# A change to a kernel

A Trainium2 kernel in Tile for eight cores. Each change is traced through the code before it is run; then its result is given, and at the end why.

## The inputs

From the reference program:

~~~python
kernel_name = 'mk_adj_preln_d4_adj_r2_0491ed'
~~~

The reference program's inputs, by name, type and shape, before any split over the cores:

~~~text
x: bfloat16 [64, 128, 128]
adj: bfloat16 [64, 128, 128]
L0_gnn_W: bfloat16 [128, 128]
L0_gnn_b: bfloat16 [128]
L1_gnn_W1: bfloat16 [128, 64]
L1_gnn_b1: bfloat16 [128]
L1_gnn_W2: bfloat16 [128, 128]
L1_gnn_b2: bfloat16 [128]
L1_gnn_Wa: bfloat16 [128, 128]
L1_gnn_Wd1: bfloat16 [128, 128]
L1_gnn_bd1: bfloat16 [128]
L1_gnn_Wd2: bfloat16 [128, 128]
L1_gnn_bd2: bfloat16 [128]
L2_gnn_W1: bfloat16 [128, 128]
L2_gnn_b1: bfloat16 [128]
L2_gnn_W2: bfloat16 [128, 128]
L2_gnn_b2: bfloat16 [128]
L2_gnn_W_ih: bfloat16 [384, 128]
L2_gnn_W_hh: bfloat16 [384, 128]
L2_gnn_b_ih: bfloat16 [384]
L2_gnn_b_hh: bfloat16 [384]
L3_gnn_W: bfloat16 [256, 128]
L3_gnn_b: bfloat16 [128]
~~~

## The kernel

This version passes the check below.

~~~python
import math
import numpy as np
import concourse.bass as bass
import concourse.tile as tile
from concourse import mybir
BF = mybir.dt.bfloat16
F32 = mybir.dt.float32
ALU = mybir.AluOpType
ACTF = mybir.ActivationFunctionType
AX = mybir.AxisListType
G = 8
HG = 4
N = 128
CAPS = [128] * 6 + [122, 112, 98, 82, 64, 48, 36, 26, 18, 18, 8, 8] + [4] * 8
OFFS = [sum(CAPS[:k]) for k in range(len(CAPS) + 1)]
S = OFFS[-1]
CH = [(0, 4), (4, 8), (8, len(CAPS))]
LN2 = math.log(2.0)
def input_shard_spec():
    sh = (("core_a", "core_b", "hbm"), None, None)
    return {"x": sh, "adj": sh}
def runs_of_equal_caps(k0, k1):
    k = k0
    while k < k1:
        e = k
        while e < k1 and CAPS[e] == CAPS[k]:
            e += 1
        yield k, e
        k = e
def kernel(tc, ins, outs):
    nc = tc.nc
    out = outs[0]
    from contextlib import ExitStack
    with tc.block(schedule_with_timeline_sim=True), ExitStack() as es:
        cp = es.enter_context(tc.sbuf_pool(name="const", bufs=1))
        sp = es.enter_context(tc.sbuf_pool(name="main", bufs=1))
        wp = es.enter_context(tc.sbuf_pool(name="work", bufs=2))
        wl = es.enter_context(tc.sbuf_pool(name="loop", bufs=3))
        pc = es.enter_context(tc.psum_pool(name="pc", bufs=1))
        cur = [0]
        def view(t, shape):
            flat = t[:, 0, :] if len(t.shape) == 3 else t[:, :]
            n = int(np.prod(shape[1:]))
            names = " ".join("abc"[:len(shape) - 1])
            return flat[0:shape[0], 0:n].rearrange(f"p ({names}) -> p {names}", **{"abc"[i]: shape[i + 1] for i in range(len(shape) - 1)}) \
                if len(shape) > 2 else flat[0:shape[0], 0:n]
        def wide(dt=F32):
            return pc.tile([N, 2, 512] if dt is F32 else [N, 2, 1024], dt, tag="W", name="pcw", bufs=3)
        def psum(shape, dt=F32, w=False):
            if w or cur[0] == "W":
                return view(wide(dt), shape)
            return view(pc.tile([N, 512] if dt is F32 else [N, 1024], dt, tag=f"c{cur[0]}", name="pcc"), shape)
        def short(n=HG):
            return wp.tile([N, HG, N], BF, tag="short", name="short", bufs=20)[:, 0:n, :]
        last, free_tables = [], []
        def table(ins):
            if last and not free_tables:
                tc.add_manual_dep(ins.ins, last[-1].ins.name,
                                  mybir.DependencyInfo(mybir.DependencyClass.NoSync, mybir.DependencyReason.DATA), reason="table order")
            last.append(ins)
        V, A, P, T = nc.vector, nc.scalar, nc.gpsimd, nc.tensor
        an = [sp.tile([N, HG, N], BF, name=f"an{h}") for h in range(2)]
        xn = [sp.tile([N, HG, N], BF, name=f"xn{h}") for h in range(2)]
        for h in range(2):
            nc.sync.dma_start(out=an[h][:], in_=ins["adj"][h * HG:(h + 1) * HG].rearrange("b i j -> i b j"))
        for h in range(2):
            nc.scalar.dma_start(out=xn[h][:], in_=ins["x"][h * HG:(h + 1) * HG].rearrange("b i j -> i b j"))
        wn = cp.tile([N, 13, N], BF, name="wn")
        w0 = cp.tile([N, N], BF, name="w0")
        br = cp.tile([14, N], BF, name="br")
        w3 = cp.tile([N, 2, N], BF, name="w3")
        def load_bias(nm, row, r):
            nc.gpsimd.dma_start(out=br[row:row + r, :], in_=ins[nm][:].rearrange("(a f) -> a f", a=r))
        iof = cp.tile([N, N], F32, name="iof")
        iop = cp.tile([N, 1], F32, name="iop")
        nc.gpsimd.iota(iof[:], pattern=[[1, N]], base=0, channel_multiplier=0, allow_small_or_imprecise_dtypes=True)
        nc.gpsimd.iota(iop[:], pattern=[[0, 1]], base=0, channel_multiplier=1, allow_small_or_imprecise_dtypes=True)
        nc.sync.dma_start(out=wn[:, 0, 0:64], in_=ins["L1_gnn_W1"][:])
        nc.sync.dma_start(out=wn[:, 1, :], in_=ins["L1_gnn_W2"][:])
        nc.sync.dma_start(out=w0[:], in_=ins["L0_gnn_W"][:])
        for k, nm in enumerate(("L0_gnn_b", "L1_gnn_b1", "L1_gnn_b2", "L1_gnn_bd1", "L1_gnn_bd2", "L2_gnn_b1", "L2_gnn_b2")):
            load_bias(nm, k, 1)
        load_bias("L2_gnn_b_ih", 7, 3)
        load_bias("L2_gnn_b_hh", 10, 3)
        load_bias("L3_gnn_b", 13, 1)
        for k, nm in enumerate(("L1_gnn_Wa", "L1_gnn_Wd1", "L1_gnn_Wd2", "L2_gnn_W1", "L2_gnn_W2")):
            nc.sync.dma_start(out=wn[:, 2 + k, :], in_=ins[nm][:])
        nc.sync.dma_start(out=wn[:, 7:10, :], in_=ins["L2_gnn_W_ih"][:].rearrange("(a o) h -> o a h", a=3))
        nc.sync.dma_start(out=wn[:, 10:13, :], in_=ins["L2_gnn_W_hh"][:].rearrange("(a o) h -> o a h", a=3))
        nc.sync.dma_start(out=w3[:], in_=ins["L3_gnn_W"][:].rearrange("(a d) o -> d a o", a=2))
        ident = cp.tile([N, N], BF, name="ident")
        upper = cp.tile([N, N], BF, name="upper")
        ones = cp.tile([N, N], BF, name="ones")
        iob = cp.tile([N, N], BF, name="iob")
        tie = cp.tile([1, HG, N], BF, name="tie")
        tiec = cp.tile([N, 1], F32, name="tiec")
        db = cp.tile([N, 1], F32, name="db")
        mh = cp.tile([N, G], F32, name="mh")
        def constants():
            V.memset(ones[:], 1.0)
            V.memset(mh[:], -0.5)
            V.tensor_copy(out=iob[:], in_=iof[:])
            V.tensor_scalar(out=ident[:], in0=iob[:], scalar1=iop[:], scalar2=None, op0=ALU.is_equal)
            V.tensor_scalar(out=upper[:], in0=iob[:], scalar1=iop[:], scalar2=None, op0=ALU.is_ge)
            for b in range(HG):
                V.tensor_scalar(out=tie[0:1, b, :], in0=iof[0:1, :], scalar1=-1.0 / 256, scalar2=None, op0=ALU.mult)
            V.tensor_scalar(out=tiec[:], in0=iop[:], scalar1=-1.0 / 256, scalar2=None, op0=ALU.mult)
            V.tensor_scalar(out=db[0:64], in0=iop[0:64], scalar1=-math.sqrt(0.5), scalar2=None, op0=ALU.mult)
            V.tensor_scalar(out=db[64:128], in0=iop[64:128], scalar1=64.0, scalar2=-math.sqrt(0.5), op0=ALU.subtract, op1=ALU.mult)
        at, perm, permT, dn, oh, ohe, oha = [], [], [], [], [], [], []
        dks, rks = [], []
        def structure(h):
            w = h == 0
            mn = wp.tile([N, HG, N], BF, name="mn")
            dk = sp.tile([N, HG], F32, name=f"dk{h}")
            dks.append(dk)
            for b in range(HG):
                V.tensor_scalar(out=mn[:, b, :], in0=an[h][:, b, :], scalar1=0.0, scalar2=None, op0=ALU.not_equal, op1=ALU.add,
                                accum_out=dk[:, b:b + 1])
            key = wp.tile([N, HG], F32, name="key")
            V.tensor_scalar(out=key[:], in0=dk[:], scalar1=tiec[:], scalar2=None, op0=ALU.add)
            dkb = wp.tile([N, HG], BF, name="dkb")
            V.tensor_copy(out=dkb[:], in_=dk[:])
            dg = wp.tile([N, HG], F32, name="dg")
            junka = wp.tile([N, N], BF, name="junka")
            for b in range(HG):
                A.activation(out=junka[:], in_=an[h][:, b, :], func=ACTF.Copy, accum_out=dg[:, b:b + 1])
            yield
            pk = psum([N, HG, N], F32, w)
            for b in range(HG):
                T.matmul(pk[:, b, :], lhsT=dkb[:, b:b + 1].broadcast_to([N, N]), rhs=ident[:], start=True, stop=False)
                T.matmul(pk[:, b, :], lhsT=ones[0:1, :], rhs=tie[:, b, :], start=False, stop=True)
            rk = sp.tile([N, HG], F32, name=f"rk{h}")
            rks.append(rk)
            junk = wp.tile([N, N], BF, name="junk")
            pm = sp.tile([N, HG, N], BF, name=f"pm{h}")
            for b in range(HG):
                V.tensor_scalar(out=junk[:], in0=pk[:, b, :], scalar1=key[:, b:b + 1], scalar2=None, op0=ALU.is_gt,
                                op1=ALU.add, accum_out=rk[:, b:b + 1])
                V.tensor_scalar(out=pm[:, b, :], in0=iob[:], scalar1=rk[:, b:b + 1], scalar2=None, op0=ALU.is_equal)
            perm.append(pm)
            dge = wp.tile([N, HG], F32, name="dge")
            P.tensor_scalar(out=dge[:], in0=dg[:], scalar1=1e-8, scalar2=None, op0=ALU.add)
            d = sp.tile([N, HG], F32, name=f"dn{h}")
            P.tensor_tensor(out=d[:], in0=dge[:], in1=mh[:, 0:HG], op=ALU.pow)
            dn.append(d)
            yield
            p2 = psum([N, HG, N], F32, w)
            for b in range(HG):
                T.matmul(p2[:, b, :], lhsT=an[h][:, b, :], rhs=pm[:, b, :], start=True, stop=True)
            ap = wp.tile([N, HG, N], BF, name="ap")
            A.copy(out=ap[:], in_=p2[:])
            ap2 = wp.tile([N, HG, N], BF, name="ap2")
            A.activation(out=ap2[:], in_=p2[:], func=ACTF.Square)
            mp = wp.tile([N, HG, N], BF, name="mp")
            V.tensor_scalar(out=mp[:], in0=ap[:], scalar1=0.0, scalar2=None, op0=ALU.not_equal)
            yield
            pr = psum([N, HG, N], F32, w)
            T.matmul(pr[:], lhsT=upper[:], rhs=mp[:], start=True, stop=True)
            rm = wp.tile([N, HG, N], BF, name="rm")
            V.tensor_tensor(out=rm[:], in0=pr[:], in1=mp[:], op=ALU.mult)
            yield
            o = sp.tile([N, HG, S], BF, name=f"oh{h}")
            oe = sp.tile([N, HG, S], BF, name=f"oe{h}")
            oa = sp.tile([N, HG, S], BF, name=f"oa{h}")
            oh.append(o)
            ohe.append(oe)
            oha.append(oa)
            def times(fac, dst, eng, ka, kb, b0, b1):
                for k0, k1 in runs_of_equal_caps(ka, kb):
                    c, n = CAPS[k0], k1 - k0
                    eng.tensor_tensor(
                        out=dst[:, b0:b1, OFFS[k0]:OFFS[k1]].rearrange("p b (n c) -> p b n c", n=n),
                        in0=o[:, b0:b1, OFFS[k0]:OFFS[k1]].rearrange("p b (n c) -> p b n c", n=n),
                        in1=fac[:, b0:b1, 0:c].unsqueeze(2).broadcast_to([N, b1 - b0, n, c]), op=ALU.mult)
            for k0, k1 in CH:
                for k in range(k0, k1):
                    c = CAPS[k]
                    V.tensor_scalar(out=o[:, :, OFFS[k]:OFFS[k] + c], in0=rm[:, :, 0:c], scalar1=float(k + 1), scalar2=None,
                                    op0=ALU.is_equal)
                times(ap, oe, V, k0, k1, 0, HG)
                yield
                if h == 0 and k0 < CH[2][0]:
                    times(ap2, oa, P, k0, k1, 0, HG)
            p3 = psum([N, HG, N], BF, w)
            for b in range(HG):
                T.transpose(p3[:, b, :], pm[:, b, :], ident[:])
            t = sp.tile([N, HG, N], BF, name=f"pmT{h}")
            A.copy(out=t[:], in_=p3[:])
            permT.append(t)
            yield
            p1 = psum([N, HG, N], BF)
            for b in range(HG):
                T.transpose(p1[:, b, :], an[h][:, b, :], ident[:])
            t = sp.tile([N, HG, N], BF, name=f"at{h}")
            A.copy(out=t[:], in_=p1[:])
            at.append(t)
            yield
            def late():
                for k0, k1 in CH if h else CH[2:]:
                    times(ap2, oa, P, k0, k1, 0, HG)
                    yield
            squares[h] = late
        squares = {}
        def later(h):
            yield from squares[h]()
        wt = cp.tile([N, 13, N], BF, name="wt")
        bc = cp.tile([N, 14], F32, name="bc")
        rs2 = cp.tile([N, 1], F32, name="rs2")
        b2f = cp.tile([N, 1], F32, name="b2f")
        brz = cp.tile([N, 2], F32, name="brz")
        w3c = cp.tile([N, 2, N], BF, name="w3c")
        def weights_first():
            V.tensor_copy(out=wn[:, 0, 64:128], in_=wn[:, 0, 0:64])
            pw = psum([N, 2, N], BF)
            for k in range(2):
                T.transpose(pw[:, k, :], wn[:, k, :], ident[:])
            A.copy(out=wt[:, 0:2, :], in_=pw)
            pb = psum([N, 14], BF)
            T.transpose(pb, br[:], ident[0:14, 0:14])
            V.tensor_copy(out=bc[:], in_=pb)
            V.reduce_sum(out=rs2[:], in_=wn[:, 1, :], axis=AX.X)
            V.tensor_scalar(out=b2f[:], in0=rs2[:], scalar1=-LN2, scalar2=bc[:, 2:3], op0=ALU.mult, op1=ALU.add)
        def weights_rest():
            for k0, k1 in ((2, 7), (7, 13)):
                pw = psum([N, k1 - k0, N], BF)
                for k in range(k0, k1):
                    T.transpose(pw[:, k - k0, :], wn[:, k, :], ident[:])
                A.copy(out=wt[:, k0:k1, :], in_=pw)
            P.tensor_tensor(out=brz[:], in0=bc[:, 7:9], in1=bc[:, 10:12], op=ALU.add)
            P.tensor_tensor(out=w3c[:, 0, :], in0=w3[:, 0, :], in1=w3[:, 1, :], op=ALU.subtract)
            P.tensor_copy(out=w3c[:, 1, :], in_=w3[:, 1, :])
        def sel(k):
            return ident[0:14, k:k + 1].broadcast_to([14, N])
        def bias(out, k, n=HG, start=True):
            T.matmul(out, lhsT=sel(k), rhs=br[:, :].unsqueeze(1).broadcast_to([14, n, N]), start=start, stop=False)
        def stats(src, n):
            st = wp.tile([N, HG, 6], F32, name="st", bufs=4)
            mv = wp.tile([N, HG, 2], F32, name="mv", bufs=4)
            for b in range(n):
                V.bn_stats(out=st[:, b, :], in_=src[:, b, :])
            for b in range(n):
                V.bn_aggr(out=mv[:, b, :], in_=st[:, b, :])
            ve = wp.tile([N, HG], F32, name="ve", bufs=4)
            P.tensor_scalar(out=ve[:, 0:n], in0=mv[:, 0:n, 1], scalar1=1e-5, scalar2=None, op0=ALU.add)
            rs = wp.tile([N, HG], F32, name="rs", bufs=4)
            P.tensor_tensor(out=rs[:, 0:n], in0=ve[:, 0:n], in1=mh[:, 0:n], op=ALU.pow)
            return mv, rs
        def norm(src, n=HG):
            mv, rs = stats(src, n)
            y = short(n)
            for b in range(n):
                V.tensor_scalar(out=y[:, b, :], in0=src[:, b, :], scalar1=mv[:, b, 0:1], scalar2=rs[:, b:b + 1],
                                op0=ALU.subtract, op1=ALU.mult)
            return y
        def to_T(src, n=HG, keep=False):
            p = psum([N, n, N], BF)
            for b in range(n):
                T.transpose(p[:, b, :], src[:, b, :], ident[:])
            t = wp.tile([N, HG, N], BF, name="h2T", bufs=3)[:, 0:n, :] if keep else short(n)
            A.activation(out=t, in_=p[:], func=ACTF.Relu)
            return t
        x1 = []
        def layer0(h):
            dd = short()
            for b in range(HG):
                A.activation(out=dd[:, b, :], in_=ident[:], func=ACTF.Copy, scale=dn[h][:, b:b + 1])
            p = psum([N, HG, N])
            for b in range(HG):
                T.matmul(p[:, b, :], lhsT=an[h][:, b, :], rhs=dd[:, b, :], start=True, stop=True)
            ats = short()
            A.copy(out=ats, in_=p[:])
            yield
            mv, rs = stats(xn[h], HG)
            r2 = wp.tile([N, HG], F32, name="r2")
            P.tensor_tensor(out=r2[:], in0=rs[:], in1=dn[h][:], op=ALU.mult)
            r3 = wp.tile([N, HG], F32, name="r3")
            P.tensor_tensor(out=r3[:], in0=mv[:, :, 0], in1=r2[:], op=ALU.mult)
            nb = wp.tile([N, HG], F32, name="nb")
            P.tensor_scalar(out=nb[:], in0=r3[:], scalar1=-1.0, scalar2=None, op0=ALU.mult)
            hd = short()
            for b in range(HG):
                A.activation(out=hd[:, b, :], in_=xn[h][:, b, :], func=ACTF.Relu, scale=r2[:, b:b + 1], bias=nb[:, b:b + 1])
            yield
            p = psum([N, HG, N])
            for b in range(HG):
                T.matmul(p[:, b, :], lhsT=hd[:, b, :], rhs=ats[:, b, :], start=True, stop=True)
            sT = short()
            A.copy(out=sT, in_=p[:])
            yield
            po = psum([N, HG, N])
            T.matmul(po[:], lhsT=ident[:], rhs=xn[h][:], start=True, stop=False)
            bias(po[:], 0, start=False)
            for b in range(HG):
                T.matmul(po[:, b, :], lhsT=sT[:, b, :], rhs=w0[:], start=False, stop=(b == HG - 1))
            t = sp.tile([N, HG, N], BF, name=f"x1{h}")
            A.copy(out=t[:], in_=po[:])
            x1.append(t)
            yield
        gs = []
        def basis(h):
            for q in range(2):
                g = sp.tile([N, S], BF, name=f"g{h}{q}")
                pk = wp.tile([N, S], BF, name="packed")
                for part in (CH[0:2], CH[2:3]):
                    pe = wide()
                    s0 = OFFS[part[0][0]]
                    for ci, (k0, k1) in enumerate(part):
                        lo, hi = OFFS[k0], OFFS[k1]
                        for u in range(2):
                            T.matmul(pe[64 * u:64 * u + 64, ci, 0:hi - lo], lhsT=ones[:, 0:64], rhs=ohe[h][:, 2 * q + u, lo:hi],
                                     start=True, stop=True)
                    e0 = OFFS[part[-1][1]]
                    flat = pe[:].rearrange("p a c -> p (a c)")[:, 0:e0 - s0]
                    table(A.activation(out=g[:, s0:e0], in_=flat, func=ACTF.Derivative_Erf, bias=db[:], scale=math.sqrt(0.5) * 63.0 / 5.0))
                    if h == 0:
                        A.copy(out=pk[:, s0:e0], in_=flat)
                    else:
                        V.tensor_copy(out=pk[:, s0:e0], in_=flat)
                    yield
                for u in range(2):
                    for v in range(2):
                        nc.sync.dma_start(out=ohe[h][64 * v:64 * v + 64, 2 * q + u, :], in_=pk[64 * u:64 * u + 64, :])
                gs.append(g)
        rfs = []
        def layer1_pre(h):
            y = norm(x1[h])
            yield
            h1T = to_T(y)
            yield
            p = psum([N, HG, N])
            for b in range(HG):
                T.matmul(p[:, b, :], lhsT=h1T[:, b, :], rhs=wt[:, 2, :], start=True, stop=True)
            rf = short()
            A.copy(out=rf[:], in_=p[:])
            rfs.append(rf)
            yield
        def layer1(h):
            rf = rfs[h]
            acc = psum([N, HG, N])
            items = [(q, k0, k1) for q in range(2) for k0, k1 in CH]
            hs, msgs = {}, {}
            for i in range(len(items) + 2):
                if i < len(items):
                    q, k0, k1 = items[i]
                    lo, hi = OFFS[k0], OFFS[k1]
                    w = hi - lo
                    g = gs[2 * h + q]
                    p1 = wide()
                    for u in range(2):
                        T.matmul(p1[:, u, 0:w], lhsT=wt[64 * u:64 * u + 64, 0, :], rhs=g[64 * u:64 * u + 64, lo:hi], start=True, stop=True)
                    hh = wl.tile([N, 2, 512], BF, name="hh")
                    table(A.activation(out=hh[:, :, 0:w], in_=p1[:, :, 0:w], func=ACTF.Softplus, bias=bc[:, 1:2], scale=math.sqrt(math.pi) / 2))
                    p3 = wide()
                    for u in range(2):
                        T.matmul(p3[:, u, 0:w], lhsT=rf[:, 2 * q + u, :], rhs=oha[h][:, 2 * q + u, lo:hi], start=True, stop=True)
                    gg = wl.tile([N, 2, 512], BF, name="gg")
                    if i % 2 == 1:
                        V.tensor_copy(out=gg[:, :, 0:w], in_=p3[:, :, 0:w])
                    else:
                        A.copy(out=gg[:, :, 0:w], in_=p3[:, :, 0:w])
                    hs[i] = (hh, gg)
                if 1 <= i <= len(items):
                    q, k0, k1 = items[i - 1]
                    w = OFFS[k1] - OFFS[k0]
                    hh, gg = hs.pop(i - 1)
                    p2 = wide()
                    for u in range(2):
                        T.matmul(p2[:, u, 0:w], lhsT=wt[:, 1, :], rhs=hh[:, u, 0:w], start=True, stop=True)
                    msg = wl.tile([N, 2, 512], BF, name="msg")
                    V.scalar_tensor_tensor(out=msg[:, :, 0:w], in0=p2[:, :, 0:w], scalar=b2f[:], in1=gg[:, :, 0:w], op0=ALU.add, op1=ALU.mult)
                    msgs[i - 1] = msg
                if i >= 2:
                    q, k0, k1 = items[i - 2]
                    msg = msgs.pop(i - 2)
                    for k in range(k0, k1):
                        c, a = CAPS[k], OFFS[k] - OFFS[k0]
                        T.matmul(acc[:, 2 * q:2 * q + 2, 0:c], lhsT=wt[:, 3, :], rhs=msg[:, :, a:a + c], start=(k == 0),
                                 stop=(k == len(CAPS) - 1))
                    if k1 == len(CAPS):
                        zf = wp.tile([N, 2, N], F32, tag="wide", name="zf", bufs=4)
                        table(A.activation(out=zf[:], in_=acc[:, 2 * q:2 * q + 2, :], func=ACTF.Softplus, bias=bc[:, 3:4], scale=1.0))
                        zT = short(2)
                        V.tensor_scalar(out=zT, in0=zf[:], scalar1=-LN2, scalar2=None, op0=ALU.add)
                        zs[h, q] = zT
                yield
        zs = {}
        x2 = [sp.tile([N, HG, N], BF, name=f"x2{h}") for h in range(2)]
        def layer1_post(h, b0, b1):
            n = b1 - b0
            p = psum([N, n, N])
            for b in range(b0, b1):
                T.matmul(p[:, b - b0, :], lhsT=zs[h, b // 2][:, b % 2, :], rhs=wt[:, 4, :], start=True, stop=True)
            y2 = short(n)
            A.copy(out=y2, in_=p[:])
            yield
            p = psum([N, n, N])
            bias(p[:], 4, n)
            for b in range(n):
                T.matmul(p[:, b, :], lhsT=permT[h][:, b0 + b, :], rhs=y2[:, b, :], start=False, stop=(b == n - 1))
            V.tensor_tensor(out=x2[h][:, b0:b1, :], in0=p[:], in1=x1[h][:, b0:b1, :], op=ALU.add)
            yield
        x3 = [sp.tile([N, HG, N], BF, name=f"x3{h}") for h in range(2)]
        mid = {}
        def layer2a(h, b0, b1):
            n = b1 - b0
            y = norm(x2[h][:, b0:b1, :], n)
            yield
            hT = to_T(y, n, True)
            yield
            p = psum([N, n, N])
            T.matmul(p[:], lhsT=wt[:, 5, :], rhs=hT, start=True, stop=True)
            m1 = short(n)
            A.activation(out=m1, in_=p[:], func=ACTF.Relu, bias=bc[:, 5:6], scale=1.0)
            yield
            p = psum([N, n, N])
            bias(p[:], 6, n)
            for b in range(n):
                T.matmul(p[:, b, :], lhsT=m1[:, b, :], rhs=wt[:, 6, :], start=False, stop=(b == n - 1))
            m2 = short(n)
            V.tensor_scalar(out=m2, in0=p[:], scalar1=0.0, scalar2=None, op0=ALU.max)
            yield
            p = psum([N, n, N])
            for b in range(n):
                T.matmul(p[:, b, :], lhsT=m2[:, b, :], rhs=at[h][:, b0 + b, :], start=True, stop=True)
            mg = wp.tile([N, HG, N], BF, name="mg", bufs=3)[:, 0:n, :]
            V.tensor_scalar(out=mg, in0=p[:], scalar1=0.0, scalar2=None, op0=ALU.max)
            for a in range(b0, b1, 2):
                mid[h, a] = hT[:, a - b0:a - b0 + 2, :], mg[:, a - b0:a - b0 + 2, :]
            yield
        def layer2b(h, b0, b1):
            n = b1 - b0
            hT, mg = mid[h, b0]
            w = psum([N, 2, 2, N])
            T.matmul(w[:, 0], lhsT=wt[:, 10, :], rhs=hT, start=True, stop=False)
            T.matmul(w[:, 0], lhsT=wt[:, 7, :], rhs=mg, start=False, stop=True)
            T.matmul(w[:, 1], lhsT=wt[:, 11, :], rhs=hT, start=True, stop=False)
            T.matmul(w[:, 1], lhsT=wt[:, 8, :], rhs=mg, start=False, stop=True)
            r = short(n)
            table(A.activation(out=r, in_=w[:, 0], func=ACTF.Sigmoid, bias=brz[:, 0:1], scale=1.0))
            z = short(n)
            table(A.activation(out=z, in_=w[:, 1], func=ACTF.Sigmoid, bias=brz[:, 1:2], scale=1.0))
            yield
            w = psum([N, 2, 2, N])
            T.matmul(w[:, 0], lhsT=wt[:, 12, :], rhs=hT, start=True, stop=True)
            T.matmul(w[:, 1], lhsT=wt[:, 9, :], rhs=mg, start=True, stop=False)
            t1 = short(n)
            V.scalar_tensor_tensor(out=t1, in0=w[:, 0], scalar=bc[:, 12:13], in1=r, op0=ALU.add, op1=ALU.mult)
            T.matmul(w[:, 1], lhsT=ident[:], rhs=t1, start=False, stop=True)
            nn = short(n)
            table(A.activation(out=nn, in_=w[:, 1], func=ACTF.Tanh, bias=bc[:, 9:10], scale=1.0))
            yield
            d = short(n)
            V.tensor_tensor(out=d, in0=hT, in1=nn, op=ALU.subtract)
            d2 = short(n)
            V.tensor_tensor(out=d2, in0=d, in1=z, op=ALU.mult)
            p = psum([N, n, N])
            for b in range(n):
                T.matmul(p[:, b, :], lhsT=nn[:, b, :], rhs=ident[:], start=(b == 0), stop=False)
            for b in range(n):
                T.matmul(p[:, b, :], lhsT=d2[:, b, :], rhs=ident[:], start=False, stop=(b == n - 1))
            V.tensor_tensor(out=x3[h][:, b0:b1, :], in0=p[:], in1=x2[h][:, b0:b1, :], op=ALU.add)
            yield
        pqs, mine, every = {}, {}, {}
        def layer3_pre(h, b0, b1):
            y = norm(x3[h][:, b0:b1, :], 2)
            yield
            hT = to_T(y, 2)
            yield
            pq = wp.tile([N, 2, 2, N], BF, name="pq", bufs=3)
            p = psum([N, 2, 2, N])
            bias(p[:, :, 0, :], 13, 2)
            for u in range(2):
                for a in range(2):
                    T.matmul(p[:, u, a, :], lhsT=hT[:, u, :], rhs=w3c[:, a, :], start=False, stop=(u == 1 and a == 1))
            A.copy(out=pq[:], in_=p[:])
            pqs[h, b0] = pq
            yield
        def layer3(h, b0, b1):
            pq = pqs[h, b0]
            vv = oha[h][:, b0:b1, :]
            for ci, (k0, k1) in enumerate(CH):
                lo, hi = OFFS[k0], OFFS[k1]
                w = hi - lo
                p1 = wide()
                for u in range(2):
                    T.matmul(p1[:, u, 0:w], lhsT=pq[:, u, 1, :], rhs=oh[h][:, b0 + u, lo:hi], start=True, stop=False)
                    for ka, kb in runs_of_equal_caps(k0, k1):
                        c, n = CAPS[ka], kb - ka
                        mm = T.matmul(p1[:, u, OFFS[ka] - lo:OFFS[kb] - lo], lhsT=pq[:, u, 0, :],
                                 rhs=perm[h][:, b0 + u, 0:c].unsqueeze(1).broadcast_to([N, n, c]), start=False, stop=(kb == k1))
                rl = wl.tile([N, 2, 512], BF, name="rl")
                A.activation(out=rl[:, :, 0:w], in_=p1[:, :, 0:w], func=ACTF.Relu)
                eng = P if ci == 1 and b0 == 0 else V
                eng.tensor_tensor(out=vv[:, :, lo:hi], in0=ohe[h][:, b0:b1, lo:hi], in1=rl[:, :, 0:w], op=ALU.mult)
                yield
            pes[h, b0] = mm
            yield
        pes = {}
        def folds(h, b0, b1):
            vv = oha[h][:, b0:b1, :]
            def slot(k, n=1):
                return vv[:, :, OFFS[k]:OFFS[k] + n * CAPS[k]]
            def fold(a, b):
                V.tensor_tensor(out=a, in0=a, in1=b, op=ALU.max)
            fold(slot(0, 2), slot(2, 2))
            fold(slot(18, 4), slot(22, 4))
            fold(slot(12)[:, :, 0:CAPS[13]], slot(13))
            fold(slot(10)[:, :, 0:CAPS[11]], slot(11))
            fold(slot(8)[:, :, 0:CAPS[9]], slot(9))
            fold(slot(18, 2), slot(20, 2))
            fold(slot(14), slot(15))
            fold(slot(16), slot(17))
            fold(slot(8)[:, :, 0:CAPS[10]], slot(10))
            fold(slot(12)[:, :, 0:CAPS[14]], slot(14))
            fold(slot(18), slot(19))
            fold(slot(0, 2), slot(4, 2))
            fold(slot(16)[:, :, 0:CAPS[18]], slot(18))
            fold(slot(8)[:, :, 0:CAPS[12]], slot(12))
            fold(slot(6)[:, :, 0:CAPS[7]], slot(7))
            fold(slot(0), slot(1))
            fold(slot(8)[:, :, 0:CAPS[16]], slot(16))
            fold(slot(0)[:, :, 0:CAPS[6]], slot(6))
            fold(slot(0)[:, :, 0:CAPS[8]], slot(8))
            yield
        def close(h, b0, b1, after=None):
            vv = oha[h][:, b0:b1, :]
            pt = psum([N, 2, N], BF)
            for u in range(2):
                t = T.transpose(pt[:, u, :], vv[:, u, 0:N], ident[:])
                if after in pes:
                    tc.add_manual_dep(t.ins, pes[after].ins.name,
                                      mybir.DependencyInfo(mybir.DependencyClass.NoSync, mybir.DependencyReason.DATA), reason="PE order")
            mr = short(2)
            A.activation(out=mr, in_=pt[:], func=ACTF.Relu)
            yield
            finish(h, b0, mr, [permT[h][:, b0 + u, :] for u in range(2)])
            yield
        def finish(h, b0, mr, order):
            p = psum([N, 2, N])
            for u in range(2):
                for e in range(2):
                    T.matmul(p[64 * u:64 * u + 64, e, :], lhsT=ident[:, e:N:2], rhs=x3[h][:, b0 + u, :], start=(e == 0), stop=False)
            for u in range(2):
                for e in range(2):
                    T.matmul(p[64 * u:64 * u + 64, e, :], lhsT=order[u][:, e:N:2], rhs=mr[:, u, :], start=False, stop=(e == 1))
            t = sp.tile([N, 2 * N], BF, name=f"mine{h}{b0}")
            V.tensor_copy(out=t[:], in_=p[:].rearrange("p e f -> p (e f)"))
            mine[h, b0] = t
        def send(h, b0, b1):
            ev = sp.tile([N, 8, 2 * N], BF, name=f"every{h}{b0}")
            with tc.collective(replica_groups=[list(range(8))], shared_outs=[ev[:]], sems=1) as cc:
                (recv,) = cc.sems
                cc.remote_dma_broadcast_einops(ev[:], mine[h, b0][:], remote_sem=recv, repeat="R p f -> S p R f")
                cc.wait_inc(recv, 16, acquire=[ev[:]])
            ov = out.rearrange("(r h q u) (p e) f -> h q u p r (e f)", r=8, h=2, q=2, u=2, e=2)
            for u in range(2):
                eng = nc.sync if u == 0 or h == 0 else nc.scalar
                eng.dma_start(out=ov[h, b0 // 2, u], in_=ev[64 * u:64 * u + 64])
            yield
        short_of_slots = []
        def flag():
            caps = cp.tile([N, len(CAPS)], F32, name="caps")
            for k, e in runs_of_equal_caps(0, len(CAPS)):
                P.memset(caps[:, k:e], float(CAPS[k]))
            over = cp.tile([N, 2, HG], BF, name="over")
            for h in range(2):
                has = wp.tile([N, HG, len(CAPS)], F32, name="has")
                V.tensor_tensor(out=has[:], in0=caps[:].unsqueeze(1).broadcast_to([N, HG, len(CAPS)]),
                                in1=rks[h][:].unsqueeze(2).broadcast_to([N, HG, len(CAPS)]), op=ALU.is_gt)
                cnt = wp.tile([N, HG], F32, name="cnt")
                V.reduce_sum(out=cnt[:], in_=has[:], axis=AX.X)
                V.tensor_tensor(out=over[:, h, :], in0=dks[h][:], in1=cnt[:], op=ALU.is_gt)
            p = psum([16, G])
            T.matmul(p, lhsT=ones[:, 0:16], rhs=over[:].rearrange("p h b -> p (h b)"), start=True, stop=True)
            own = cp.tile([16, G], BF, name="own")
            V.tensor_copy(out=own[:], in_=p)
            each = cp.tile([16, 8, G], BF, name="each")
            with tc.collective(replica_groups=[list(range(8))], shared_outs=[each[:]], sems=1) as cc:
                (recv,) = cc.sems
                cc.remote_dma_broadcast_einops(each[:], own[:], remote_sem=recv, repeat="R p f -> S p R f")
                cc.wait_inc(recv, 16, acquire=[each[:]])
            anyf = cp.tile([1, 1], F32, name="anyf")
            V.reduce_max(out=anyf[:], in_=each[0:1].rearrange("p r f -> p (r f)"), axis=AX.X)
            anyi = cp.tile([1, 1], mybir.dt.int32, name="anyi")
            V.tensor_copy(out=anyi[:], in_=anyf[:])
            short_of_slots.append(nc.values_load(anyi[:], min_val=0, max_val=N))
        def dense():
            with tc.If(short_of_slots[0] > 0), tc.sbuf_pool(name="dense", bufs=1) as dp:
                free_tables.append(True)
                cur[0] = 0
                def run(stage, *where):
                    for _ in stage(*where):
                        pass
                def rows(h, b, i):
                    pa = psum([N, 4, N])
                    for e in range(4):
                        T.matmul(pa[:, e, :], lhsT=ident[:, bass.ds(i + e, 1)].broadcast_to([N, N]), rhs=an[h][:, b, :], start=True, stop=True)
                    return pa
                def dense_layer1(h, b, h1T):
                    p = psum([N, N])
                    T.matmul(p, lhsT=wt[:, 2, :], rhs=h1T[:, b, :], start=True, stop=True)
                    rfT = dp.tile([N, N], F32, name="rfT")
                    V.tensor_copy(out=rfT[:], in_=p)
                    ys = dp.tile([N, N], F32, name="ys")
                    with tc.For_i(0, N, 4) as i:
                        pa = rows(h, b, i)
                        g = wp.tile([N, 4, N], BF, tag="short", name="dgauss", bufs=20)[0:64]
                        A.activation(out=g, in_=pa[0:64], func=ACTF.Derivative_Erf, bias=db[0:64], scale=math.sqrt(0.5) * 63.0 / 5.0)
                        sq = wl.tile([N, 4, N], F32, tag="hh", name="dsq")
                        A.activation(out=sq[:], in_=pa, func=ACTF.Square)
                        p1 = view(wide(), [N, 4, N])
                        T.matmul(p1, lhsT=wt[0:64, 0, :], rhs=g, start=True, stop=True)
                        hh = short()
                        A.activation(out=hh[:], in_=p1, func=ACTF.Softplus, bias=bc[:, 1:2], scale=math.sqrt(math.pi) / 2)
                        p2 = view(wide(), [N, 4, N])
                        T.matmul(p2, lhsT=wt[:, 1, :], rhs=hh[:], start=True, stop=True)
                        ms = wl.tile([N, 4, N], F32, tag="msg", name="dms")
                        V.scalar_tensor_tensor(out=ms[:], in0=p2, scalar=b2f[:], in1=sq[:], op0=ALU.add, op1=ALU.mult)
                        mr = wl.tile([N, 4, N], F32, tag="gg", name="dmr")
                        V.tensor_tensor(out=mr[:], in0=ms[:], in1=rfT[:].unsqueeze(1).broadcast_to([N, 4, N]), op=ALU.mult)
                        V.reduce_sum(out=ys[:, bass.ds(i, 4)], in_=mr[:], axis=AX.X)
                    yb = dp.tile([N, N], BF, name="yb")
                    V.tensor_copy(out=yb[:], in_=ys[:])
                    p = psum([N, N])
                    T.matmul(p, lhsT=wt[:, 3, :], rhs=yb[:], start=True, stop=True)
                    zf = dp.tile([N, N], F32, name="dzf")
                    A.activation(out=zf[:], in_=p, func=ACTF.Softplus, bias=bc[:, 3:4], scale=1.0)
                    zT = dp.tile([N, N], BF, name="dzT")
                    V.tensor_scalar(out=zT[:], in0=zf[:], scalar1=-LN2, scalar2=None, op0=ALU.add)
                    p = psum([N, 1, N])
                    bias(p, 4, 1)
                    T.matmul(p[:, 0, :], lhsT=zT[:], rhs=wt[:, 4, :], start=False, stop=True)
                    V.tensor_tensor(out=x2[h][:, b, :], in0=p[:, 0, :], in1=x1[h][:, b, :], op=ALU.add)
                def dense_layer3(h, b0):
                    pq = pqs[h, b0]
                    mx = dp.tile([N, 2, N], F32, name="mx")
                    for u in range(2):
                        with tc.For_i(0, N, 4) as i:
                            pa = rows(h, b0 + u, i)
                            p1 = view(wide(), [N, 4, N])
                            T.matmul(p1, lhsT=pq[:, u, 1, :], rhs=ident[:].unsqueeze(1).broadcast_to([N, 4, N]), start=True, stop=False)
                            T.matmul(p1, lhsT=pq[:, u, 0, :], rhs=ident[:, bass.ds(i, 4)].unsqueeze(2).broadcast_to([N, 4, N]), start=False, stop=True)
                            rl = wl.tile([N, 4, N], F32, tag="rl", name="drl")
                            A.activation(out=rl[:], in_=p1, func=ACTF.Relu)
                            pr = wl.tile([N, 4, N], F32, tag="msg", name="dpr")
                            V.tensor_tensor(out=pr[:], in0=rl[:], in1=pa, op=ALU.mult)
                            V.reduce_max(out=mx[:, u, bass.ds(i, 4)], in_=pr[:], axis=AX.X)
                    mb = dp.tile([N, 2, N], BF, name="mb")
                    V.tensor_copy(out=mb[:], in_=mx[:])
                    pt = psum([N, 2, N], BF)
                    for u in range(2):
                        T.transpose(pt[:, u, :], mb[:, u, :], ident[:])
                    mr = short(2)
                    A.copy(out=mr, in_=pt)
                    finish(h, b0, mr, [ident[:], ident[:]])
                for h in range(2):
                    h1T = to_T(norm(x1[h]), HG, True)
                    for b in range(HG):
                        dense_layer1(h, b, h1T)
                    run(layer2a, h, 0, HG)
                    for b0 in (0, 2):
                        run(layer2b, h, b0, b0 + 2)
                        run(layer3_pre, h, b0, b0 + 2)
                        dense_layer3(h, b0)
                        run(send, h, b0, b0 + 2)
        def chain(bank, *stages):
            for stage, *where in stages:
                for _ in stage(*where):
                    yield bank
        def wait(n):
            for _ in range(n):
                yield
        def call(f):
            f()
            yield
        def weave(*gens):
            live = [(c, chain(c, *st)) for c, *st in gens]
            while live:
                for item in list(live):
                    cur[0] = item[0]
                    if next(item[1], None) is None:
                        live.remove(item)
        lo, hi, al = (0, 2), (2, 4), (0, 4)
        E = mybir.EngineType
        with tc.manual_schedule(engines={E.DVE, E.Pool}):
            constants()
            weave((0, (structure, 0)))
        with tc.manual_schedule(engines={E.Pool}):
            weave((0, (call, weights_first), (basis, 0), (layer0, 0), (call, weights_rest), (layer1_pre, 0), (later, 0)))
            weave((1, (structure, 1), (basis, 1)))
            flag()
        with tc.manual_schedule(engines={E.Pool}):
            weave((0, (layer1, 0)), (1, (layer0, 1), (layer1_pre, 1)), (1, (later, 1)))
        weave((1, (layer1, 1)), (0, (layer1_post, 0, *al), (layer2a, 0, *al)), ("W", (wait, 6), (layer1_post, 1, *lo), (layer2a, 1, *lo)))
        with tc.manual_schedule(engines={E.PE}):
            weave((1, (layer1_post, 1, *hi), (layer2a, 1, *hi), (layer2b, 1, *hi), (layer3_pre, 1, *hi)), (0, (layer2b, 0, *lo), (layer3_pre, 0, *lo)),
                  ("W", (layer2b, 0, *hi), (layer3_pre, 0, *hi)), ("W", (layer2b, 1, *lo), (layer3_pre, 1, *lo)))
            weave(("W", (layer3, 0, *lo), (folds, 0, *lo)), ("W", (layer3, 0, *hi), (folds, 0, *hi)))
            weave((0, (layer3, 1, *lo), (folds, 1, *lo)), (1, (close, 0, *lo, (1, 0)), (send, 0, *lo), (close, 0, *hi, (1, 0)), (send, 0, *hi)))
            weave(("W", (layer3, 1, *hi), (folds, 1, *hi), (close, 1, *hi), (send, 1, *hi)), (0, (wait, 3), (close, 1, *lo, (1, 2)), (send, 1, *lo)))
        dense()
~~~

## The check

Each version is built for the chip and then run in the instruction-level simulator with its race detector on. The run must end, and the outputs must be finite and agree with the reference within bounds. A version can fail by a data race, a semaphore race, a deadlock, NaN or inf, wrong values, a read of memory that it has not written, or a refusal by the build. The simulator fills memory that was never written with NaN and refuses most reads of bytes that still belong to an earlier tile. Tile gives a tile its slot at its first write; tiles of one tag take their slots in the order in which the code first writes them, while other ready work may be reordered; a deadlock over slots is found when the kernel is built.

## Change 1, to the kernel above

~~~diff
--- before.py
+++ after.py
@@ -693,7 +693,7 @@
         with tc.manual_schedule(engines={E.Pool}):
             weave((0, (layer1, 0)), (1, (layer0, 1), (layer1_pre, 1)), (1, (later, 1)))
         weave((1, (layer1, 1)), (0, (layer1_post, 0, *al), (layer2a, 0, *al)), ("W", (wait, 6), (layer1_post, 1, *lo), (layer2a, 1, *lo)))
-        with tc.manual_schedule(engines={E.PE}):
+        with tc.manual_schedule(engines={E.Activation}):
             weave((1, (layer1_post, 1, *hi), (layer2a, 1, *hi), (layer2b, 1, *hi), (layer3_pre, 1, *hi)), (0, (layer2b, 0, *lo), (layer3_pre, 0, *lo)),
                   ("W", (layer2b, 0, *hi), (layer3_pre, 0, *hi)), ("W", (layer2b, 1, *lo), (layer3_pre, 1, *lo)))
             weave(("W", (layer3, 0, *lo), (folds, 0, *lo)), ("W", (layer3, 0, *hi), (folds, 0, *hi)))
~~~

### Trace

1. The diff has one hunk. `tc.manual_schedule(engines={E.PE})` becomes `tc.manual_schedule(engines={E.Activation})` around the last four `weave` calls. No shape, index, operand, pool size or collective changes. The order held to the code is now that of ScalarE's instructions. TensorE's become open to reordering. The tags that the block writes are `c0`, `c1`, `W` (bufs=3), `short` (20), `h2T` (3), `mg` (3), `pq` (3), `rl` (3) and the small `st`, `mv`, `ve`, `rs` (4).

2. Does freeing TensorE lose a data order? PSUM accumulations such as `start=(b == 0)` followed by `start=False` into `p` are same-tile writes, so they stay tracked dependencies. In `close`, `tc.add_manual_dep(t.ins, pes[after].ins.name, ...)` is added only `if after in pes`.
   In the third weave, `close 0 lo` runs in round 1, before `pes[1, 0]` exists, and gets no edge. `close 0 hi` runs in round 4, after `layer3` sets it in that round, and gets one. That edge points from a later transpose to an earlier matmul on one engine. It closes no cycle by itself.

3. Does the ScalarE order clash with the `table` edges? Each edge goes from an activation to the one traced before it, which is the code order that the manual block also keeps. The two agree.

4. With ScalarE in code order, can a ScalarE write wait for a slot whose release lies behind a later ScalarE instruction? `short` first: in `layer2b`, `r` and `z` come in one step, `t1` and `nn` in the next, `d` and `d2` in the last. Four interleaved chains keep well under 20 alive, and all their readers fall inside the same weave. No such wait there.

5. `h2T` and `mg`: `layer2a` runs for (0, 0..4), (1, 0..2) and (1, 2..4). That gives three tiles of each against bufs=3, so no fourth waits before `dense`. This closes.

6. `pq`: `pq = wp.tile([N, 2, 2, N], BF, name="pq", bufs=3)` is first written by `A.copy(out=pq[:], in_=p[:])`. The first weave calls `layer3_pre` four times. The three short chains take three rounds of `layer2b` and three of `layer3_pre`, so in round 6 they write (0,0), (0,2) and (1,0). Chain 1 has 2 + 5 + 3 + 3 steps and writes (1,2) in round 13. The fourth tile needs a slot from one of the first three.

7. When is the first of those released? Its readers are the matmuls in `layer3`, `lhsT=pq[:, u, 1, :]` and `lhsT=pq[:, u, 0, :]`, in all three chunks of `CH`. For (0,0) and (0,2) these are in the second weave, for (1,0) in the third. So the fourth `A.copy` must follow the last chunk's matmuls of `layer3(0, 0, 2)` or of another `layer3`, which come later in the code.

8. Can those matmuls all run before any ScalarE instruction of the second weave? They write `p1 = wide()`, tag `W`, bufs=3, in this order: (0,0) chunk 0, (0,2) chunk 0, (0,0) chunk 1, (0,2) chunk 1, (0,0) chunk 2. The chunk 2 tile of (0,0) is the fifth. The earlier `W` tiles of the first weave can be drained, so three slots serve the first three tiles.
   The fourth needs one of those released, and its reader is `A.activation(out=rl[:, :, 0:w], in_=p1[:, :, 0:w], func=ACTF.Relu)` on ScalarE. Tag order keeps the fifth behind the fourth, whatever TensorE reorders.

9. The cycle, then: the fourth `pq` copy waits for the chunk 2 matmuls of (0,0). Those wait for `W` slots. The slots wait for the first `Relu` of `layer3`. That `Relu` stands behind the fourth `pq` copy in ScalarE's code order, now fixed. Releasing (0,2) instead needs the sixth `W` tile, which is worse. Releasing (1,0) needs the third weave, whose `Relu`s come later still.

10. Why did the version before not meet this? With only TensorE in code order, the (1,2) matmuls fill `p` in bank `c1` and the copy may wait. The second weave uses only `W`, so its `Relu`s on a free ScalarE pass the copy and drain the slots. Bank `c1` is next used by `close` in the third weave, after a `pq` tile has been released. The fourth copy fits there.

11. Remaining places: `rl` is written on ScalarE and read by `eng.tensor_tensor` in the same step, so it adds no second cycle. No operand legality or SBUF size changed.

12. Weighing: the one fault is a slot cycle over `pq`, `W` and ScalarE's fixed order. It holds on every schedule that keeps that order, and it is met while slots are assigned, before any simulated value. The forecast is a deadlock found by the build.

Verdict before the run: it deadlocks (chance of passing: 4 in 100).

### Result

The version deadlocked.

~~~text
concourse.bass_interp.DeadlockException: Deadlock detected!
Tile pcw_1447 (needed by I-1448, InstMatmult from kernel.py::487) is waiting for a slot of tag 'W' of pool 'pc' (bufs=3); all of that tag's slots are held by pcw_1419, pcw_1427, pcw_1435.
Tile pq_1411 (needed by I-1418, InstTensorCopy from kernel.py::476) is waiting for a slot of tag 'pq' (without tag= or offset=, a tile's tag is its name) of pool 'work' (bufs=3); all of that tag's slots are held by pq_1337, pq_1345, pq_1353.
If the tiles on a line above must be live at the same time, raise bufs= for their tag or give some of them another tag.
Core 0, ins I-1425, InstActivation from kernel.py::493 deadlocked waiting for instruction I-1418, InstTensorCopy from kernel.py::476 to start in instruction I-1425
Core 0, ins I-1426, InstTensorTensor from kernel.py::495 deadlocked waiting for instruction I-1425, InstActivation from kernel.py::493 to complete in instruction I-1426
Core 0, ins I-1433, InstActivation from kernel.py::493 deadlocked waiting for instruction I-1425, InstActivation from kernel.py::493 to start in instruction I-1433
Core 0, ins I-1434, InstTensorTensor from kernel.py::495 deadlocked waiting for instruction I-1433, InstActivation from kernel.py::493 to complete in instruction I-1434
Core 0, ins I-1445, InstActivation from kernel.py::493 deadlocked waiting for instruction I-1433, InstActivation from kernel.py::493 to start in instruction I-1445
Core 0, ins I-1449, InstMatmult from kernel.py::490 deadlocked waiting for instruction I-1448, InstMatmult from kernel.py::487 to start in instruction I-1449
Core 0, ins I-1450, InstMatmult from kernel.py::490 deadlocked waiting for instruction I-1448, InstMatmult from kernel.py::487 to start in instruction I-1450
Core 0, ins I-1450, InstMatmult from kernel.py::490 deadlocked waiting for instruction I-1449, InstMatmult from kernel.py::490 to start in instruction I-1450
Core 0, ins I-1451, InstMatmult from kernel.py::490 deadlocked waiting for in
~~~

## Trying a fix

Steps 6 to 9 found it: pq_1411 is the (1,2) tile, its copy I-1418 holds back the Relu I-1425 on ScalarE, and pcw_1447 is the fifth W tile. A fourth pq slot frees that copy from layer3's matmuls while ScalarE keeps its order.

~~~diff
--- before.py
+++ after.py
@@ -468,5 +468,5 @@
             hT = to_T(y, 2)
             yield
-            pq = wp.tile([N, 2, 2, N], BF, name="pq", bufs=3)
+            pq = wp.tile([N, 2, 2, N], BF, name="pq", bufs=4)
             p = psum([N, 2, 2, N])
             bias(p[:, :, 0, :], 13, 2)
~~~

All four pq tiles before dense() get a slot at once, so I-1418 can precede every Relu. The slot adds 1024 bytes per partition; the pools recount to about 209200 of about 212,800. The other tags' earlier readers stand before the next writer in the code, short included. The remaining risk is TensorE's free order in layer2b, whose two halves of w share a bank and its written-bits; queue order should cover it. Chance of passing: 87 in 100.

The patched version passed the check.

The run confirms that a fourth `pq` slot removes the deadlock, and that the pools fit; it was not run on a chip. The patch cures the fault and keeps ScalarE's order. It gives up 1024 bytes per partition. "pcw_1447 is the fifth W tile" is false: it is the fourth, (0,2) chunk 1, as the numbering shows. "every Relu" holds only for those that the code writes after `I-1418`, in `layer3` and later; those of `to_T` and `layer2a` in the first weave stand before it. TensorE's free order in `layer2b` was tested on this schedule.

## Why change 1 failed

The deciding rule, from the code and the message: a held engine order must not put the instruction that frees a slot behind one that waits on the chain needing that slot. In the kernel before the change ScalarE's order was not held, so the `Relu`s of `layer3` could pass the fourth `pq` copy. That freedom, not the number of slots, protected `pq` and `W` there.

On a chip. The build stops while the instructions are being ordered, so no program exists and nothing reaches a chip.

The trace in hindsight. The forecast was right. Step 1's tag list is incomplete: it leaves out the single-slot tiles of `x3`, `mine` and `every`, which are also first written in the block and play no part in the cycle. Steps 6 to 9 decided it and hold. The message stops one `W` tile earlier than step 8's fifth, at the fourth. Step 10's account of the earlier version, that the `Relu`s pass the waiting copy, is likely: that version passed, but its schedule is not printed. The patched version passed with ScalarE's order held and one more `pq` slot, which bears out the cycle and agrees with steps 2 to 5, though it tests none of them alone.

To carry over. When a change alters which engine `manual_schedule` holds to code order, list that engine's first writes of tiles whose tag is full, and check that no release they need depends on a later instruction of the same engine, here through `pq` and `W`.
